# Router logits computed expert-major in PSUM quadrants and turned back per block, with a new pacing of loads, statistics and projection work in the first phase

A Trainium2 kernel in Tile, reviewed for correctness before it was run.

## The reference

~~~python
import numpy as np
import jax
import jax.numpy as jnp
def _softmax(x, axis=-1):
    return jax.nn.softmax(x, axis=axis)
def _gelu(x):
    return jax.nn.gelu(x, approximate=True)
def _silu(x):
    return jax.nn.silu(x)
def _sigmoid(x):
    return jax.nn.sigmoid(x)
def _layernorm(x, axis=-1, eps=1e-05):
    m = jnp.mean(x, axis=axis, keepdims=True)
    v = jnp.var(x, axis=axis, keepdims=True)
    return (x - m) / jnp.sqrt(v + eps)
def _scatter_add(tgt, idx, src, axis=0):
    return tgt.at[idx].add(src)
def _segment_sum(src, seg, n):
    return jax.ops.segment_sum(src, seg, n)
kernel_name = 'mk_recurrent_d1_jaxref_r4_b70172'
def setup_inputs(seed: int=0):
    np.random.seed(seed)
    _w = jnp.asarray
    def _L0_attn_setup():
        import jax, jax.numpy as jnp
        import numpy as np
        NUM_HEADS = 16
        key = jax.random.key(seed)
        ks = jax.random.split(key, 11)
        B, S, D = (4, 256, 256)
        M = 128
        hd = D // NUM_HEADS
        s = 0.02
        return {'x': jax.random.normal(ks[0], (B, S, D), jnp.float32), 'Wq': jax.random.normal(ks[1], (D, D), jnp.float32) * s, 'bq': jax.random.normal(ks[2], (D,), jnp.float32) * s, 'Wk': jax.random.normal(ks[3], (D, D), jnp.float32) * s, 'bk': jax.random.normal(ks[4], (D,), jnp.float32) * s, 'Wv': jax.random.normal(ks[5], (D, D), jnp.float32) * s, 'bv': jax.random.normal(ks[6], (D,), jnp.float32) * s, 'Wo': jax.random.normal(ks[7], (D, D), jnp.float32) * s, 'bo': jax.random.normal(ks[8], (D,), jnp.float32) * s, 'rel_k': jax.random.normal(ks[9], (2 * M + 1, hd), jnp.float32), 'rel_v': jax.random.normal(ks[10], (2 * M + 1, hd), jnp.float32)}
    _L0_attn_in = _L0_attn_setup()
    def _L0_ffn_setup():
        import jax, jax.numpy as jnp
        import numpy as np
        D = 256
        H = 1024
        E = 8
        B, N = (2, 512)
        key = jax.random.key(seed)
        ks = jax.random.split(key, 5)
        x = jax.random.normal(ks[0], (B, N, D), dtype=jnp.float32)
        W1 = jax.random.normal(ks[1], (E, D, H), dtype=jnp.float32) / np.sqrt(D)
        W2 = jax.random.normal(ks[2], (E, H, D), dtype=jnp.float32) / np.sqrt(H)
        Wg = jax.random.normal(ks[3], (D, E), dtype=jnp.float32) / np.sqrt(D)
        bg = jax.random.normal(ks[4], (E,), dtype=jnp.float32) * 0.01
        return {'x': x, 'W1': W1, 'W2': W2, 'Wg': Wg, 'bg': bg}
    _L0_ffn_in = _L0_ffn_setup()
    _d = {'L0_attn_x': _L0_attn_in['x'], 'L0_attn_Wq': _L0_attn_in['Wq'], 'L0_attn_bq': _L0_attn_in['bq'], 'L0_attn_Wk': _L0_attn_in['Wk'], 'L0_attn_bk': _L0_attn_in['bk'], 'L0_attn_Wv': _L0_attn_in['Wv'], 'L0_attn_bv': _L0_attn_in['bv'], 'L0_attn_Wo': _L0_attn_in['Wo'], 'L0_attn_bo': _L0_attn_in['bo'], 'L0_attn_rel_k': _L0_attn_in['rel_k'], 'L0_attn_rel_v': _L0_attn_in['rel_v'], 'L0_ffn_W1': _L0_ffn_in['W1'], 'L0_ffn_W2': _L0_ffn_in['W2'], 'L0_ffn_Wg': _L0_ffn_in['Wg'], 'L0_ffn_bg': _L0_ffn_in['bg']}
    _x0 = _d['L0_attn_x']
    _d['L0_attn_x'] = jax.random.normal(jax.random.fold_in(jax.random.key(seed), 1), (2, 2048, 256), dtype=_x0.dtype)
    del _x0
    return _d
def reference(L0_attn_x, L0_attn_Wq, L0_attn_bq, L0_attn_Wk, L0_attn_bk, L0_attn_Wv, L0_attn_bv, L0_attn_Wo, L0_attn_bo, L0_attn_rel_k, L0_attn_rel_v, L0_ffn_W1, L0_ffn_W2, L0_ffn_Wg, L0_ffn_bg):
    def _L0_attn_ref(x, Wq, bq, Wk, bk, Wv, bv, Wo, bo, rel_k, rel_v):
        import jax, jax.numpy as jnp
        import numpy as np
        NUM_HEADS = 16
        B, S, D = x.shape
        H = NUM_HEADS
        hd = D // H
        M = (rel_k.shape[0] - 1) // 2
        def proj(W, b):
            return (x @ W.T + b).reshape(B, S, H, hd).transpose(0, 2, 1, 3)
        q = proj(Wq, bq)
        k = proj(Wk, bk)
        v = proj(Wv, bv)
        r = jnp.arange(S)
        idx = jnp.clip(r[None, :] - r[:, None], -M, M) + M
        rpk = rel_k[idx]
        rpv = rel_v[idx]
        content = jnp.einsum('bhqd,bhkd->bhqk', q, k)
        relative = jnp.einsum('bhqd,qkd->bhqk', q, rpk)
        scores = (content + relative) / jnp.sqrt(jnp.float32(hd))
        w = jax.nn.softmax(scores, axis=-1)
        out = jnp.einsum('bhqk,bhkd->bhqd', w, v) + jnp.einsum('bhqk,qkd->bhqd', w, rpv)
        out = out.transpose(0, 2, 1, 3).reshape(B, S, D)
        return out @ Wo.T + bo
    def _L0_ffn_ref(x, W1, W2, Wg, bg):
        import jax, jax.numpy as jnp
        import numpy as np
        D = 256
        H = 1024
        E = 8
        B, N = (2, 512)
        b, n, d = x.shape
        e = Wg.shape[1]
        xf = x.reshape(b * n, d)
        logits = xf @ Wg + bg
        one_hot = jax.nn.one_hot(jnp.argmax(logits, axis=-1), e, dtype=x.dtype)
        h = jax.nn.gelu(jnp.einsum('td,edh->eth', xf, W1), approximate=True)
        y = jnp.einsum('eth,ehd->etd', h, W2)
        out = jnp.einsum('etd,te->td', y, one_hot)
        return out.reshape(b, n, d)
    x = L0_attn_x
    xn = _layernorm(x, axis=-1)
    s = _L0_attn_ref(xn, L0_attn_Wq, L0_attn_bq, L0_attn_Wk, L0_attn_bk, L0_attn_Wv, L0_attn_bv, L0_attn_Wo, L0_attn_bo, L0_attn_rel_k, L0_attn_rel_v)
    g = _silu(_L0_ffn_ref(xn, L0_ffn_W1, L0_ffn_W2, L0_ffn_Wg, L0_ffn_bg))
    x = x + s * g
    return x
_drawn_inputs = setup_inputs
def setup_inputs(seed=0):
    import zlib
    import numpy as np
    out = dict(_drawn_inputs(seed))
    spreads = {}
    factors = {'L0_attn_Wq': 4.998,
     'L0_attn_bq': 8.0,
     'L0_attn_Wk': 8.0,
     'L0_attn_bk': 64.0,
     'L0_attn_Wv': 8.0,
     'L0_attn_bv': 25.07,
     'L0_attn_bo': 7.984,
     'L0_attn_rel_k': 4.4,
     'L0_ffn_bg': 7.518}
    for name, (base, spread) in spreads.items():
        noise = np.random.default_rng([zlib.crc32(name.encode()), seed]).standard_normal(out[name].shape)
        drawn = base * np.exp(spread * noise) if base else spread * noise
        out[name] = jnp.asarray(drawn.astype(out[name].dtype))
    for name, factor in factors.items():
        out[name] = (out[name] * factor).astype(out[name].dtype)
    return out
~~~

## The kernel before

This version passed the check below.

Parts that the change does not touch are left out, as marked.

~~~python
from contextlib import ExitStack
import concourse.bass as bass
import concourse.tile as tile
from concourse import mybir
from concourse._compat import with_exitstack
from concourse.masks import make_identity
F32 = mybir.dt.float32
I32 = mybir.dt.int32
AF = mybir.ActivationFunctionType
ALU = mybir.AluOpType
AX = mybir.AxisListType
PSUM = bass.MemoryType.PSUM
DRAM = bass.MemoryType.DRAM
P = 128
HEADS = 16
HD = 16
HG = 4
NG = HEADS // HG
ONE = 30
RIGHT = 31
SUM = 16
MASS = 17
VW = MASS + 1
LOW = -3.0e38
GREATEST = 1e20
EPS = 1e-5
TB = 512
TE = 256
@with_exitstack
def attn_moe_gate_kernel(
# ... lines 31 to 47 left out
    w2: bass.AP,
    wg: bass.AP,
    bg: bass.AP,
    out: bass.AP,
):
    nc = tc.nc
    B, S, D = x.shape
    T = B * S
    E, _, H = w1.shape
    ND, NH, NT = D // P, H // P, T // P
    NC, NQ = S // P, S // TB
    CB = TB // P
    xf = x.flatten_outer_dims()
    of = out.flatten_outer_dims()
    const = ctx.enter_context(tc.tile_pool(name="const", bufs=1))
    dram = ctx.enter_context(tc.tile_pool(name="dram", bufs=1, space=DRAM))
    NE = T // TE + E - 1
    NUSE = NE - 4
    AE = TE // P
    NB = NE * AE
    NCH = B * NG * NC
    NU = NCH // CB
    NI = T // TB
    xn_d = dram.tile([T, D], F32, name="xn_d")
    NL = NI // 2
    xT_d = dram.tile([(NI - NL) * P, ND * TB], F32, name="xT_d")
    gate_d = dram.tile([P, NT * D], F32, name="gate_d")
    ys_d = dram.tile([NE * TE, D], F32, name="ys_d")
    q_d = dram.tile([HEADS * 32, T], F32, name="q_d")
    k_d = dram.tile([D, T], F32, name="k_d")
    v_d = dram.tile([NI * P, NG * CB * HG * VW], F32, name="v_d")
    qr_d = [dram.tile([P, HG * TB], F32, name=f"qr_d{n}") for n in range(3)]
    def load(name, shape, src, pool=const):
        t = pool.tile(shape, F32, name=name)
        nc.gpsimd.dma_start(out=t, in_=src)
        return t
    ident = const.tile([P, P], F32, name="ident")
    eps_t = const.tile([P, 1], F32, name="eps_t")
    wg_t = const.tile([P, ND, E], F32, name="wg_t")
    bg_t = const.tile([P, E], F32, name="bg_t")
    rank = const.tile([P, E], F32, name="rank")
    rve = const.tile([P, 2, HD], F32, name="rve")
    slot = const.tile([P, NT], I32, name="slot")
    token = const.tile([P, NB], I32, name="token")
    expert = const.tile([P, NE], I32, name="expert")
    filled = const.tile([P, 1], I32, name="filled")
    bq_t = const.tile([P, ND], F32, name="bq_t")
    bk_t = const.tile([P, ND], F32, name="bk_t")
    rights = [const.tile([P, HEADS], F32, name=f"right{a}") for a in range(ND)]
    vdiff = const.tile([P, HD], F32, name="vdiff")
    rel0 = const.tile([P, 1], F32, name="rel0")
    q_homes = [const.tile([P, TB], F32, name=f"qh{n}") for n in range(3)]
    k_homes = [const.tile([P, S], F32, name=f"kT{n}") for n in range(2)]
    stat = const.tile([P, NCH, HG, 2], F32, name="stat")
    sums = const.tile([P, NU, CB, HG], F32, name="sums")
    zeros = const.tile([P, HG, P], F32, name="zeros")
    shifts = [const.tile([P, HG, 32], F32, name=f"shift{n}") for n in range(2 * CB)]
    feeding = ExitStack()
    feed = feeding.enter_context(tc.tile_pool(name="feed", bufs=2, side="right"))
    q_heads = q_d.rearrange("(h r) t -> h r t", r=32)
    def head_rows(a, r0, r1, cols):
        n = HEADS // ND
        return q_heads[a * n : (a + 1) * n, r0:r1, cols]
    def get_weights(i, pool):
        e = nc.sync.value_load(expert[0:1, i : i + 1], min_val=0, max_val=E - 1)
        w1_t = pool.tile([P, ND, H], F32, name="w1_t")
# ... lines 114 to 116 left out
        w2_t = pool.tile([P, NH, D], F32, name="w2_t")
        nc.sync.dma_start(
            out=w2_t, in_=w2[bass.ds(e, 1), :, :].rearrange("o (k p) d -> p (o k) d", p=P)
        )
        return w1_t, w2_t
    def get_tokens(i, pool):
        xs = pool.tile([P, AE, D], F32, name="xs")
        for a in range(AE):
# ... lines 125 to 130 left out
            )
        return xs
    with ExitStack() as own:
        ln1 = own.enter_context(tc.tile_pool(name="ln1", bufs=1))
        prp = own.enter_context(tc.tile_pool(name="proj", bufs=2))
        lnps = own.enter_context(tc.tile_pool(name="lnps", bufs=3, space=PSUM))
        lgps = own.enter_context(tc.tile_pool(name="lgps", bufs=1, space=PSUM))
        pps = own.enter_context(tc.tile_pool(name="pps", bufs=4, space=PSUM))
        lnx = own.enter_context(ExitStack())
        lnp = lnx.enter_context(tc.tile_pool(name="ln", bufs=4))
        xtp = lnx.enter_context(tc.tile_pool(name="xt", bufs=6))
        order = own.enter_context(ExitStack())
        order.enter_context(tc.manual_schedule())
        xts = {}
        def get_x(i):
            xts[i] = xtp.tile([P, CB, D], F32, name="xt")
            if i == 0:
                for c in range(CB):
                    eng = nc.scalar if c % 2 else nc.sync
                    eng.dma_start(out=xts[i][:, c, :], in_=xf[c * P : (c + 1) * P, :])
                return
            nc.sync.dma_start(
                out=xts[i], in_=xf[i * TB : (i + 1) * TB, :].rearrange("(c p) d -> p c d", p=P)
            )
        for i in range(6):
            get_x(i)
            if i == 0:
                nc.scalar.dma_start(out=wg_t, in_=wg.rearrange("(k p) e -> p k e", p=P))
                nc.scalar.dma_start(out=bg_t, in_=bg.partition_broadcast(P))
        make_identity(nc, ident)
        nc.vector.memset(eps_t, EPS)
        for e in range(E):
# ... lines 163 to 169 left out
        bvl = load("bvl", [P, HEADS, HD], bv.partition_broadcast(P), ln1)
        nc.gpsimd.dma_start(out=rve, in_=relv_ends.partition_broadcast(P))
        xnT = ln1.tile([P, ND, T], F32, name="xnT")
        plog = lgps.tile([P, NT, E], F32, name="plog")
        before = ln1.tile([P, P], F32, name="before")
        ones = ln1.tile([P, P], F32, name="ones")
        begin = ln1.tile([P, NE], F32, name="begin")
        place = ln1.tile([P, P], I32, name="place")
        placef = ln1.tile([P, P], F32, name="placef")
        number = ln1.tile([P, NT], I32, name="number")
        numberf = ln1.tile([P, NT], F32, name="numberf")
        right = ln1.tile([P, HEADS], F32, name="right")
        vts = [ln1.tile([P, NG, CB, HG, VW], F32, name=f"vt{n}") for n in range(2)]
        first = ln1.tile([P, E], F32, name="first")
        stats = {}
        def take_stats(i):
            st = lnp.tile([P, CB, 6], F32, name="st")
            mv = lnp.tile([P, CB, 2], F32, name="mv")
            for c in range(CB):
                nc.vector.bn_stats(out=st[:, c, :], in_=xts[i][:, c, :])
                nc.vector.bn_aggr(out=mv[:, c, :], in_=st[:, c, :])
            sd = lnp.tile([P, CB], F32, name="sd")
            nc.scalar.activation(sd, mv[:, :, 1], AF.Sqrt, bias=eps_t)
            stats[i] = mv, sd
        def normalise(i):
            mv, sd = stats.pop(i)
            xt = xts.pop(i)
            rs = lnp.tile([P, CB], F32, name="rs")
            nc.vector.reciprocal(rs, sd)
            xn = lnp.tile([P, CB, D], F32, name="xn")
# ... lines 200 to 207 left out
            for k in range(ND):
                ps = lnps.tile([P, CB, P], F32, name="tps")
                for c in range(CB):
                    nc.tensor.transpose(ps[:, c, :], xn[:, c, k * P : (k + 1) * P], ident)
                nc.scalar.copy(
                    xnT[:, k, i * TB : (i + 1) * TB], ps.rearrange("p c q -> p (c q)")
                )
        def logits(i):
            for t in range(i * CB, (i + 1) * CB):
                for k in range(ND):
                    nc.tensor.matmul(
                        plog[:, t, :],
                        lhsT=xnT[:, k, t * P : (t + 1) * P],
                        rhs=wg_t[:, k, :],
                        start=(k == 0),
                        stop=(k == ND - 1),
                    )
        qs = {}
        def project(i, w, a, bias, scale, dst, name):
            cols = slice(i * TB, (i + 1) * TB)
            ps = pps.tile([P, TB], F32, name="pp")
            for k in range(ND):
                nc.tensor.matmul(
                    ps,
                    lhsT=w[:, k, a * P : (a + 1) * P],
                    rhs=xnT[:, k, cols],
                    start=(k == 0),
                    stop=(k == ND - 1),
                )
            t = prp.tile([P, TB], F32, name=name)
            nc.scalar.activation(t, ps, AF.Identity, bias=bias[:, a : a + 1], scale=scale)
            nc.sync.dma_start(out=dst(a, cols), in_=t)
            return t
        def to_queries(a, cols):
            return head_rows(a, 0, HD, cols)
        def to_keys_d(a, cols):
            return k_d[a * P : (a + 1) * P, cols]
        def queries(i, a):
            qs[i, a] = project(i, wq_t, a, bq_t, HD**-0.5, to_queries, f"q{a}")
        def keys(i, a):
            project(i, wk_t, a, bk_t, 1.0, to_keys_d, f"k{a}")
        def right_rows(i):
            cols = slice(i * TB, (i + 1) * TB)
            ps = pps.tile([HEADS, TB], F32, name="pp")
            for a in range(ND):
                nc.tensor.matmul(
                    ps, lhsT=rights[a], rhs=qs.pop((i, a)), start=(a == 0), stop=(a == ND - 1)
                )
            rt = prp.tile([HEADS, TB], F32, name="rt")
            nc.scalar.copy(rt, ps)
            nc.sync.dma_start(out=q_heads[:, RIGHT, cols], in_=rt)
        def values_of(i, half):
            vt = vts[i % 2]
            ps = pps.tile([P, 2, HEADS, HD], F32, name="pp")
            for c in range(2):
                t0 = i * TB + (2 * half + c) * P
                for k in range(ND):
                    nc.tensor.matmul(
                        ps[:, c, :, :],
                        lhsT=xnT[:, k, t0 : t0 + P],
                        rhs=wv_t[:, k, :],
                        start=(k == 0),
                        stop=(k == ND - 1),
                    )
            for c in range(2):
                nc.vector.tensor_tensor(
                    vt[:, :, 2 * half + c, :, :HD],
                    ps[:, c, :, :].rearrange("p (g j) x -> p g j x", j=HG),
                    bvl.rearrange("p (g j) x -> p g j x", j=HG),
                    ALU.add,
                )
            if half == 1:
# ... lines 280 to 283 left out
        for i in range(NL):
# ... lines 285 to 287 left out
            if not 0 < i < 3:
                pieces, later = pieces + later, []
        def work_pieces(n):
            for what, *args in pieces[:n]:
                what(*args)
            del pieces[:n]
        wo_t = const.tile([P, ND, D], F32, name="wo_t")
        bo_t = const.tile([P, D], F32, name="bo_t")
        relk_t = const.tile([P, TB], F32, name="relk_t")
        rvd = const.tile([P, 2, 32], F32, name="rvd")
        ones_r = ln1.tile([P, 1], F32, name="ones_r")
        def set_up():
# ... lines 300 to 304 left out
            nc.gpsimd.dma_start(out=rvd[:, :, :HD], in_=relv.rearrange("(a p) d -> p a d", p=P))
        take_stats(0)
        for i in range(NI):
            if i + 6 < NI:
                get_x(i + 6)
            if i > 0 and i + 1 < NI:
                take_stats(i + 1)
            normalise(i)
            if i == 0:
                take_stats(1)
            if i == 1:
                nc.vector.tensor_scalar(bq_t, bq_t, HD**-0.5, None, ALU.mult)
                nc.vector.tensor_scalar(bk_t, bk_t, rkc[:, 0:1], None, ALU.add)
                nc.vector.tensor_tensor(
                    right, rkc[:, 1:2].to_broadcast([P, HEADS]),
                    rkc[:, 0:1].to_broadcast([P, HEADS]), ALU.subtract,
                )
                for a in range(ND):
# ... lines 323 to 337 left out
                nc.gpsimd.iota(
                    begin, pattern=[[TE, NE]], base=0, channel_multiplier=0,
                    allow_small_or_imprecise_dtypes=True,
                )
                nc.gpsimd.iota(place, pattern=[[1, P]], base=0, channel_multiplier=0)
                nc.gpsimd.iota(number, pattern=[[P, NT]], base=0, channel_multiplier=1)
                nc.vector.tensor_tensor(
                    bvl, bvl, rve[:, 0:1, :].to_broadcast([P, HEADS, HD]), ALU.add
                )
            if i > 0:
                logits(i - 1)
                work_pieces(1)
            if i > NL:
                n = i - 1 - NL
                nc.sync.dma_start(
                    out=xT_d[n * P : (n + 1) * P, :].rearrange("p (k t) -> p k t", k=ND),
                    in_=xnT[:, :, (i - 1) * TB : i * TB],
                )
            if i == 4:
                for vt in vts:
                    nc.gpsimd.memset(vt, 1.0)
                set_up()
        logits(NI - 1)
        work_pieces(1)
        nc.sync.dma_start(
            out=xT_d[(NI - 1 - NL) * P :, :].rearrange("p (k t) -> p k t", k=ND),
            in_=xnT[:, :, (NI - 1) * TB :],
        )
        lnx.close()
        lg = ln1.tile([P, NT, E], F32, name="lg")
        nc.vector.tensor_tensor(
            lg, plog, bg_t.unsqueeze(1).to_broadcast([P, NT, E]), ALU.add
        )
        top = ln1.tile([P, NT, 1], F32, name="top")
        nc.vector.tensor_reduce(top, lg, AX.X, ALU.max)
        key = ln1.tile([P, NT, E], F32, name="key")
        nc.vector.tensor_tensor(key, lg, top.to_broadcast([P, NT, E]), ALU.is_equal)
        nc.vector.tensor_tensor(
            key, key, rank.unsqueeze(1).to_broadcast([P, NT, E]), ALU.mult
        )
        top2 = ln1.tile([P, NT, 1], F32, name="top2")
        nc.vector.tensor_reduce(top2, key, AX.X, ALU.max)
        onehot = ln1.tile([P, NT, E], F32, name="onehot")
        nc.vector.tensor_tensor(onehot, key, top2.to_broadcast([P, NT, E]), ALU.is_equal)
        work_pieces(2)
        flat = onehot.rearrange("p t e -> p (t e)")
        pr = lnps.tile([P, NT, E], F32, name="tps")
        nc.tensor.matmul(pr.rearrange("p t e -> p (t e)"), lhsT=before, rhs=flat, start=True, stop=True)
        pt = lnps.tile([P, NT, E], F32, name="tps")
        nc.tensor.matmul(pt.rearrange("p t e -> p (t e)"), lhsT=ones, rhs=flat, start=True, stop=True)
        tot = ln1.tile([P, NT, E], F32, name="tot")
        nc.vector.tensor_copy(tot, pt)
        run = tot
        step = 1
        while step < NT:
            nxt = ln1.tile([P, NT, E], F32, name=f"run{step}")
            nc.vector.tensor_copy(nxt[:, :step, :], run[:, :step, :])
            nc.vector.tensor_tensor(nxt[:, step:, :], run[:, step:, :], run[:, : NT - step, :], ALU.add)
            run, step = nxt, step * 2
        ni = ln1.tile([P, E], I32, name="ni")
        nc.vector.tensor_scalar(ni, run[:, NT - 1, :], float(TE - 1), None, ALU.add)
        bits = TE.bit_length() - 1
        nc.vector.tensor_scalar(ni, ni, bits, bits, ALU.arith_shift_right, ALU.logical_shift_left)
        ends = ln1.tile([P, E], F32, name="ends")
        nc.vector.tensor_copy(ends, ni)
        nc.vector.memset(first[:, 0:1], 0.0)
        for e in range(1, E):
            nc.vector.tensor_copy(first[:, e : e + 1], ends[:, e - 1 : e])
            nc.vector.tensor_tensor(
                ends[:, e : e + 1], ends[:, e : e + 1], ends[:, e - 1 : e], ALU.add
            )
        at = ln1.tile([P, NT, E], F32, name="at")
        nc.vector.tensor_tensor(at, run, tot, ALU.subtract)
        nc.vector.tensor_tensor(at, pr, at, ALU.add)
        nc.vector.tensor_tensor(at, at, first.unsqueeze(1).to_broadcast([P, NT, E]), ALU.add)
        nc.vector.tensor_tensor(at, at, onehot, ALU.mult)
        slotf = ln1.tile([P, NT, 1], F32, name="slotf")
        nc.vector.tensor_reduce(slotf, at, AX.X, ALU.add)
        nc.vector.tensor_copy(slot, slotf[:, :, 0])
        tables = own.enter_context(tc.tile_pool(name="tables", bufs=1))
        nc.vector.tensor_copy(placef, place)
        nc.vector.tensor_copy(numberf, number)
        half = ln1.tile([P, NT], I32, name="half")
        blockf = ln1.tile([P, NT, 1], F32, name="blockf")
        nc.vector.tensor_scalar(half, slot, 7, None, ALU.arith_shift_right)
        nc.vector.tensor_copy(blockf[:, :, 0], half)
        spot = ln1.tile([P, NT, 1], F32, name="spot")
# ... lines 425 to 427 left out
        inblock = tables.tile([P, NT, NB], F32, name="inblock")
        nc.vector.tensor_tensor(
            inblock,
            placef[:, :NB].unsqueeze(1).to_broadcast([P, NT, NB]),
            blockf.to_broadcast([P, NT, NB]),
            ALU.is_equal,
        )
        nc.vector.tensor_tensor(
            inblock, inblock, numberf.unsqueeze(2).to_broadcast([P, NT, NB]), ALU.mult
        )
        atplace = tables.tile([P, NT, P], F32, name="atplace")
        ptok = lnps.tile([P, P], F32, name="tps")
        for i in range(NI):
            ts = slice(i * CB, (i + 1) * CB)
            nc.vector.tensor_tensor(
                atplace[:, ts, :],
                placef.unsqueeze(1).to_broadcast([P, CB, P]),
                spot[:, ts, :].to_broadcast([P, CB, P]),
                ALU.is_equal,
            )
        over = ln1.tile([P, NE, E], F32, name="over")
        nc.vector.tensor_tensor(
            over,
            ends.unsqueeze(1).to_broadcast([P, NE, E]),
            begin.unsqueeze(2).to_broadcast([P, NE, E]),
            ALU.is_le,
        )
        expf = ln1.tile([P, NE, 1], F32, name="expf")
        nc.vector.tensor_reduce(expf, over, AX.X, ALU.add)
        nc.vector.tensor_scalar(expert, expf[:, :, 0], float(E - 1), None, ALU.min)
        nc.vector.tensor_copy(filled, ends[:, E - 1 : E])
        for t in k_homes:
            nc.vector.tensor_copy(t, ones_r.to_broadcast([P, S]))
        nc.vector.tensor_tensor(vdiff, rve[:, 1, :], rve[:, 0, :], ALU.subtract)
        nc.vector.tensor_copy(rel0, relk_t[:, 0:1])
        nc.vector.tensor_scalar(relk_t, relk_t, rel0, None, ALU.subtract)
        nc.vector.tensor_tensor(
            rvd[:, :, :HD], rvd[:, :, :HD], rve[:, 0:1, :].to_broadcast([P, 2, HD]), ALU.subtract
        )
        work_pieces(13)
        for t in range(NT):
            nc.tensor.matmul(
                ptok[:NB, :], lhsT=inblock[:, t, :], rhs=atplace[:, t, :], start=(t == 0),
                stop=(t == NT - 1),
            )
        tokb = ln1.tile([P, P], F32, name="tokb")
        nc.vector.tensor_copy(tokb[:NB, :], ptok[:NB, :])
        work_pieces(1)
        ps = lnps.tile([P, NB], F32, name="tps")
        nc.tensor.transpose(ps, tokb[:NB, :], ident[:NB, :NB])
        nc.vector.tensor_copy(token, ps)
        inputs = [get_tokens(i, feed) for i in range(2)]
# ... lines 480 to 482 left out
        for z in shifts:
            nc.gpsimd.memset(z, 0.0)
        work_pieces(len(pieces))
        for z in qr_d:
            nc.sync.dma_start(out=z.rearrange("p (j r) -> p j r", r=TB)[:, :, :P], in_=zeros)
# ... lines 488 to 492 left out
    accp = ctx.enter_context(tc.tile_pool(name="sacc", bufs=1))
    outp = ctx.enter_context(tc.tile_pool(name="outp", bufs=2))
    late = {}
    def load_late(part):
        if part == 0:
            tiles = [outp.tile([P, ND, D], F32, name=n) for n in ("gt", "gt", "xo", "xo")]
# ... lines 499 to 501 left out
            xT = accp.tile([P, S // P, D], F32, name="sacc").rearrange("p c d -> p (c d)")
            xT = xT[:, : (NI - NL) * ND * TB]
            late["xT"] = xT.rearrange("p (i k t) -> p i k t", k=ND, t=TB)
        if part < 3:
            w = (wq, wk, wv)[part]
            nc.sync.dma_start(out=late["w"][part], in_=w.rearrange("(k p) m -> p k m", p=P))
            return
        n = part - 3
        nc.sync.dma_start(
# ... lines 511 to 513 left out
    def work(tiles, weights, inputs, feed):
        with (
            tc.tile_pool(name="hid", bufs=2, reuse_waits="tile") as hidp,
            tc.tile_pool(name="xps", bufs=2, space=PSUM) as xps,
            tc.tile_pool(name="hps", bufs=4, space=PSUM) as hps,
            tc.tile_pool(name="yps", bufs=2, space=PSUM) as yps,
            tc.manual_schedule(),
        ):
            def turn(xs):
                ps = xps.tile([P, ND, TE], F32, name="xp")
                for k in range(ND):
                    for a in range(AE):
                        nc.tensor.transpose(
                            ps[:, k, a * P : (a + 1) * P], xs[:, a, k * P : (k + 1) * P], ident
                        )
                xsT = hidp.tile([P, ND, TE], F32, name="xsT")
                nc.vector.tensor_copy(xsT, ps)
                return xsT
            if not inputs:
                inputs = [get_tokens(i, feed) for i in tiles[:2]]
                weights = [get_weights(i, feed) for i in tiles[:2]]
            xsT = turn(inputs.pop(0))
            for n, i in enumerate(tiles):
                if 1 <= n <= NI and tiles[0] == 0:
                    for a in range(ND):
                        rows = (HEADS // ND) * (RIGHT - HD)
# ... lines 540 to 544 left out
                hT = hidp.tile([P, NH, TE], F32, name="hT")
                for h in range(0, NH, 2):
                    ps = hps.tile([P, 2, TE], F32, name="hp")
                    for m in range(2):
                        for k in range(ND):
                            nc.tensor.matmul(
                                ps[:, m, :],
                                lhsT=w1_t[:, k, (h + m) * P : (h + m + 1) * P],
# ... lines 553 to 561 left out
                yp = yps.tile([P, AE, D], F32, name="yp")
                for a in range(AE):
                    for h in range(NH):
                        nc.tensor.matmul(
                            yp[:, a, :],
                            lhsT=hT[:, h, a * P : (a + 1) * P],
# ... lines 568 to 571 left out
                if n + 2 < len(tiles):
                    weights.append(get_weights(tiles[n + 2], feed))
                if tiles[0] == 0 and 8 <= n < 11 + NI - NL:
                    load_late(n - 8)
                ys = hidp.tile([P, AE, D], F32, name="ys")
# ... lines 577 to 583 left out
    with tc.If(slots > NUSE * TE):
        with tc.tile_pool(name="feed2", bufs=2) as feed2:
            work(list(range(NUSE, NE)), [], [], feed2)
    def chunk(c):
        return slice(c * P, (c + 1) * P)
    def attention(again):
        with ExitStack() as own:
            _attention(own, again)
    def _attention(own, again):
        exps = own.enter_context(tc.tile_pool(name="exps", bufs=18))
        gop = own.enter_context(tc.tile_pool(name="gout", bufs=3))
        gpp = own.enter_context(tc.tile_pool(name="gprod", bufs=2))
        vtp = own.enter_context(tc.tile_pool(name="vt", bufs=2))
        kvp = own.enter_context(tc.tile_pool(name="kv", bufs=2))
        qrp = own.enter_context(tc.tile_pool(name="qr", bufs=2))
        rp = own.enter_context(tc.tile_pool(name="r", bufs=3))
        bandp = own.enter_context(tc.tile_pool(name="band", bufs=2))
        wrtp = own.enter_context(tc.tile_pool(name="wrt", bufs=1))
        smp = own.enter_context(tc.tile_pool(name="small", bufs=2))
        finp = own.enter_context(tc.tile_pool(name="fin", bufs=2))
        onp = own.enter_context(tc.tile_pool(name="on", bufs=5))
        scr = own.enter_context(tc.tile_pool(name="scr", bufs=3, space=DRAM))
        sps = own.enter_context(tc.tile_pool(name="sps", bufs=5, space=PSUM))
        avps = own.enter_context(tc.tile_pool(name="avps", bufs=1, space=PSUM))
        mps = own.enter_context(tc.tile_pool(name="mps", bufs=2, space=PSUM))
        own.enter_context(tc.manual_schedule())
        groups, units, chunks, accs, turned = {}, {}, {}, {}, {}
        def load_q(U):
            G, u = divmod(U, NQ)
            b, g = divmod(G, NG)
            q = q_homes[U % 3]
            t0 = b * S + u * TB
            nc.sync.dma_start(out=q, in_=q_d[g * P : (g + 1) * P, t0 : t0 + TB])
            units[U] = {"G": G, "c0": u * CB, "q": q}
        def load_kv(G, part):
            b, g = divmod(G, NG)
            if part == 0:
                v = kvp.tile([P, NC, HG, VW], F32, name="v")
                groups[G] = {"kT": k_homes[G % 2], "v": v}
            if part < HG:
# ... lines 624 to 627 left out
                )
                return
            i, w = part - HG, CB * HG * VW
            n = b * NQ + i
# ... lines 632 to 636 left out
        def late_rows(i, n, a):
            cols = slice((NL + i) * TB, (NL + i + 1) * TB)
            w = late["w"][n]
            ps = sps.tile([P, TB], F32, name="sp")
            for k in range(ND):
                nc.tensor.matmul(
                    ps, lhsT=w[:, k, a * P : (a + 1) * P], rhs=late["xT"][:, i, k, :],
                    start=(k == 0), stop=(k == ND - 1),
                )
            t = exps.tile([P, TB], F32, name="ex")
            bias, scale = ((bq_t, HD**-0.5), (bk_t, 1.0))[n]
            nc.scalar.activation(t, ps, AF.Identity, bias=bias[:, a : a + 1], scale=scale)
            dst = k_d[a * P : (a + 1) * P, cols] if n else head_rows(a, 0, HD, cols)
            nc.scalar.dma_start(out=dst, in_=t)
            if n == 0:
                lateq[i, a] = t
        def late_right(i):
            cols = slice((NL + i) * TB, (NL + i + 1) * TB)
            ps = sps.tile([P, TB], F32, name="sp")
            for a in range(ND):
                nc.tensor.matmul(
                    ps[:HEADS, :], lhsT=rights[a], rhs=lateq.pop((i, a)), start=(a == 0),
                    stop=(a == ND - 1),
                )
            rt = exps.tile([P, TB], F32, name="ex")
            nc.scalar.copy(rt[:HEADS, :], ps[:HEADS, :])
            nc.scalar.dma_start(out=q_heads[:, RIGHT, cols], in_=rt[:HEADS, :])
        def late_values(i, half):
            vt = vtp.tile([P, NG, 2, HG, VW], F32, name="vt")
            nc.gpsimd.memset(vt, 1.0)
            if (i, half) == (0, 0):
                nc.vector.tensor_tensor(
                    late["bvl"], late["bvl"], rve[:, 0:1, :].to_broadcast([P, HEADS, HD]), ALU.add
                )
            ps = sps.tile([P, 2, NG, HG, HD], F32, name="sp")
            for c in range(2):
                t0 = (2 * half + c) * P
                for k in range(ND):
                    nc.tensor.matmul(
                        ps[:, c, :, :, :].rearrange("p g j x -> p (g j x)"),
                        lhsT=late["xT"][:, i, k, t0 : t0 + P],
                        rhs=late["w"][2][:, k, :],
                        start=(k == 0),
                        stop=(k == ND - 1),
                    )
            for c in range(2):
                nc.vector.tensor_tensor(
                    vt[:, :, c, :, :HD],
                    ps[:, c, :, :, :],
                    late["bvl"].rearrange("p (g j) x -> p g j x", j=HG),
                    ALU.add,
                )
            late["v"].append((i, half, vt))
# ... lines 690 to 700 left out
        late_pieces = []
        for i in range(NI - NL):
            late_pieces += [(late_rows, i, 0, 0), (late_rows, i, 0, 1)]
            late_pieces += [(late_rows, i, 1, 0), (late_rows, i, 1, 1)]
            late_pieces += [(late_right, i), (late_values, i, 0), (late_values, i, 1)]
        gates = {}
        def gate(t, stage):
            if stage == 0:
                gates[t] = gop.tile([P, D], F32, name="yt")
# ... lines 710 to 714 left out
                )
                return
            if stage == 2:
                nc.sync.dma_start(out=gate_d[:, t * D : (t + 1) * D], in_=gates.pop(t))
                return
            yt = gates[t]
            gt = gates[t] = gpp.tile([P, D], F32, name="gt2")
            nc.scalar.activation(gt, yt, AF.Tanh, scale=0.5)
            nc.gpsimd.tensor_scalar(gt, gt, 0.5, 0.5, ALU.mult, ALU.add)
            nc.gpsimd.tensor_tensor(gt, gt, yt, ALU.mult)
        def chunk_of(n):
            if n not in chunks:
                un = units[n // CB]
                c = un["c0"] + n % CB
                lo, hi = max(c - 1, 0), min(c + 2, NC)
                far = [(a, True) for a in range(lo)] + [(a, False) for a in range(hi, NC)]
                chunks[n] = {
                    "un": un, "gr": groups[un["G"]], "c": c, "i": n % CB, "lo": lo, "hi": hi,
                    "f0": lo - c + 1, "f1": hi - c + 1, "far": far,
                }
            return chunks[n]
        def off_band(n):
            ch = chunk_of(n)
            q, kT, i = ch["un"]["q"], ch["gr"]["kT"], ch["i"]
            banks = -(-len(ch["far"]) // CB)
            most = smp.tile([P, HG, CB], F32, name="most")
            for s in range(banks):
                keys = ch["far"][s * CB : (s + 1) * CB]
                for j in range(HG):
                    ps = sps.tile([P, TB], F32, name="sp")
                    to = 0
                    for left in (True, False):
                        these = [a for a, side in keys if side == left]
                        if these:
                            rows, w = RIGHT if left else RIGHT + 1, len(these) * P
                            nc.tensor.matmul(
                                ps[:, to : to + w],
                                lhsT=q[32 * j : 32 * j + rows, chunk(i)],
                                rhs=kT[32 * j : 32 * j + rows, these[0] * P : these[0] * P + w],
                                start=True,
                                stop=True,
                            )
                            to += w
                    nc.vector.tensor_reduce(most[:, j, s : s + 1], ps[:, :to], AX.X, ALU.max)
            nc.vector.tensor_reduce(stat[:, n, :, 1:2], most[:, :, :banks], AX.X, ALU.max)
        def rel_scores(n, j):
            ch = chunk_of(n)
            if "qr" not in ch:
                ch["qr"] = qrp.tile([P, 2, HG, 3 * P], F32, name="qr")
                chunk_of(n + 1)["qr"] = ch["qr"]
            ps = sps.tile([P, TB], F32, name="sp")
            for x in range(2):
                nc.tensor.matmul(
                    ps[:, 2 * x * P : 2 * (x + 1) * P],
                    lhsT=ch["un"]["q"][32 * j : 32 * j + 32, chunk(ch["i"] + x)],
                    rhs=relk_t[32 * j : 32 * j + 32, P : 3 * P],
                    start=True,
                    stop=True,
                )
# ... lines 774 to 778 left out
        def to_keys(n):
# ... lines 780 to 786 left out
            ch["r"] = rp.tile([P, HG, 3 * P], F32, name="r")
# ... lines 788 to 793 left out
        def band_scores(n, j):
# ... lines 795 to 797 left out
            ps = sps.tile([P, TB], F32, name="sp")
# ... lines 799 to 824 left out
        def band_weights(n, heads):
# ... lines 826 to 840 left out
            d = scr.tile([P, HG * 3 * P], F32, name="w_d")
            nc.gpsimd.dma_start(out=d, in_=r.rearrange("p j k -> p (j k)"))
            if f1 == 3:
                ch["wm"] = wrtp.tile([P, HG, P], F32, name="wm")
# ... lines 845 to 850 left out
            ch["wr"] = bandp.tile([P, HG, 2 * P], F32, name="wr")
# ... lines 852 to 855 left out
        def put_shifts(U):
            ps = mps.tile([P, TB], F32, name="mp")
# ... lines 858 to 862 left out
        def turn_band(n, part):
# ... lines 864 to 868 left out
            if part == 0:
                ch["wt"] = bandp.tile([P, HG * 3, P], F32, name="wt")
            ps = mps.tile([P, HG, P], F32, name="mp")
# ... lines 872 to 878 left out
        def turn_rel(n, pair):
            ch = chunk_of(n)
            if pair == 0:
                ch["wrt"] = wrtp.tile([P, HG, 2, P], F32, name="wrt")
            ps = mps.tile([P, 2, 2, P], F32, name="mp")
# ... lines 884 to 891 left out
        def band_values(n):
# ... lines 893 to 895 left out
            if ch["i"] == 0:
                un["band"] = bandp.tile([P, TB], F32, name="band")
            ps = mps.tile([P, P], F32, name="mp")
            def add(lhsT, rhs, start=False, stop=False):
                for j in range(HG):
                    w = lhsT(j)
# ... lines 902 to 931 left out
        def far_scores(U, tile_, j, exs):
# ... lines 933 to 935 left out
            ps = sps.tile([P, TB], F32, name="sp")
# ... lines 937 to 944 left out
            def drain():
                exs[j] = exps.tile([P, TB], F32, name="ex")
# ... lines 947 to 962 left out
        def open_values(U):
            units[U]["av"] = avps.tile([P, TB], F32, name="av")
            nc.vector.memset(units[U]["av"], 0.0)
        def close_values(U):
            un = units[U]
            un["o"] = finp.tile([P, TB], F32, name="o")
# ... lines 969 to 980 left out
        def finish(U, stage):
# ... lines 982 to 984 left out
            if stage == 0:
                ps = mps.tile([P, CB, HG, 32], F32, name="mp")
# ... lines 987 to 990 left out
                rec = smp.tile([P, CB, HG], F32, name="rec")
                nc.vector.reciprocal(rec, ps[:, :, :, SUM])
                right = smp.tile([P, CB, HG], F32, name="rights")
# ... lines 994 to 997 left out
                if g % 2 == 0:
                    turned[b, c0] = onp.tile([P, CB, 2, HG, HD], F32, name="on")
# ... lines 1000 to 1006 left out
                more = smp.tile(wide, F32, name="more")
# ... lines 1008 to 1014 left out
            if g == NG - 1 and stage < 2 and U < NU - 1:
                load_end(U, stage, [outp.tile([P, 2, D], F32, name=x) for x in ("gt", "xo")])
            if stage == 0 or g % 2 == 0:
                return
            if stage == 1:
                on = turned.pop((b, c0))
                ps = mps.tile([P, TB], F32, name="mp")
# ... lines 1022 to 1029 left out
            if g == 1 and c == 0:
                accs[b] = accp.tile([P, NC, D], F32, name="sacc")
            ps = mps.tile([P, 2, D], F32, name="mp")
# ... lines 1033 to 1095 left out
        while n < NCH or values or any(queues) or n <= NCH + 2 * CB + 1:
# ... lines 1097 to 1148 left out
            if n == NCH + 1:
                homes = qrp.tile([P, 2, HG, 3 * P], F32, name="qr").rearrange("p x j r -> p (x j r)")
# ... lines 1151 to 1196 left out
    with (
        tc.tile_pool(name="flag", bufs=1) as fp,
        tc.tile_pool(name="flagps", bufs=1, space=PSUM) as fps,
    ):
        most = fp.tile([P, 1], F32, name="most")
        nc.vector.tensor_reduce(most, sums.rearrange("p u c j -> p (u c j)"), AX.X, ALU.max)
        least = fp.tile([P, 1], F32, name="least")
        nc.vector.tensor_scalar(least, most, GREATEST, None, ALU.is_lt)
        every = fp.tile([P, P], F32, name="every")
        nc.gpsimd.memset(every, 1.0)
        ps = fps.tile([P, 1], F32, name="count")
        nc.tensor.matmul(ps, lhsT=every, rhs=least, start=True, stop=True)
        flag = const.tile([P, 1], I32, name="flag")
# ... lines 1210 to 1213 left out
def _layout(i):
    import numpy as np
    a = {k[3:]: np.asarray(v) for k, v in i.items()}
    D = a["attn_x"].shape[-1]
# ... lines 1218 to 1223 left out
    return {
# ... lines 1225 to 1234 left out
        "relk_cols": np.tile(rk[[0, -1]].T, (P // HD, 1)),
# ... lines 1236 to 1243 left out
def kernel(**inputs):
# ... lines 1245 to 1249 left out
    for name, a in _layout(inputs).items():
        a = np.ascontiguousarray(a)
        arrays[f"in_{name}_dram"] = a
        args[name] = nc.dram_tensor(
            f"in_{name}_dram", a.shape, mybir.dt.from_np(a.dtype), kind="ExternalInput"
        ).ap()
    args["out"] = nc.dram_tensor("out_0_dram", args["x"].shape, F32, kind="ExternalOutput").ap()
# ... lines 1257 to 1261 left out
~~~

## The change

The router weights become the stationary operand, padded to 32 columns. The four 128-token chunks of a 512-token block then fill the four PSUM quadrants of one bank, and one transpose per block returns tokens to partitions. The bias add moves into each block, so no whole-table add remains after the loop. Projection pieces are issued between the logits and their transpose to cover the ScalarE copy, two per trip instead of one. The second x block is loaded in four chunks on two queues, and the third block's statistics are taken after the block before it is normalised.

~~~diff
--- before.py
+++ after.py
@@ -82,9 +82,9 @@
         nc.gpsimd.dma_start(out=t, in_=src)
         return t
     ident = const.tile([P, P], F32, name="ident")
     eps_t = const.tile([P, 1], F32, name="eps_t")
-    wg_t = const.tile([P, ND, E], F32, name="wg_t")
+    wg_t = const.tile([P, ND, 32], F32, name="wg_t")
     bg_t = const.tile([P, E], F32, name="bg_t")
     rank = const.tile([P, E], F32, name="rank")
     rve = const.tile([P, 2, HD], F32, name="rve")
     slot = const.tile([P, NT], I32, name="slot")
@@ -143,20 +143,22 @@
         order.enter_context(tc.manual_schedule())
         xts = {}
         def get_x(i):
             xts[i] = xtp.tile([P, CB, D], F32, name="xt")
-            if i == 0:
+            if i < 2:
                 for c in range(CB):
+                    t0 = i * TB + c * P
                     eng = nc.scalar if c % 2 else nc.sync
-                    eng.dma_start(out=xts[i][:, c, :], in_=xf[c * P : (c + 1) * P, :])
+                    eng.dma_start(out=xts[i][:, c, :], in_=xf[t0 : t0 + P, :])
                 return
             nc.sync.dma_start(
                 out=xts[i], in_=xf[i * TB : (i + 1) * TB, :].rearrange("(c p) d -> p c d", p=P)
             )
+        nc.vector.memset(wg_t, 0.0)
         for i in range(6):
             get_x(i)
-            if i == 0:
-                nc.scalar.dma_start(out=wg_t, in_=wg.rearrange("(k p) e -> p k e", p=P))
+            if i == 1:
+                nc.scalar.dma_start(out=wg_t[:, :, :E], in_=wg.rearrange("(k p) e -> p k e", p=P))
                 nc.scalar.dma_start(out=bg_t, in_=bg.partition_broadcast(P))
         make_identity(nc, ident)
         nc.vector.memset(eps_t, EPS)
         for e in range(E):
@@ -169,9 +171,9 @@
         wv_t = load("wv_t", [P, ND, D], wv.rearrange("(k p) m -> p k m", p=P), ln1)
         bvl = load("bvl", [P, HEADS, HD], bv.partition_broadcast(P), ln1)
         nc.gpsimd.dma_start(out=rve, in_=relv_ends.partition_broadcast(P))
         xnT = ln1.tile([P, ND, T], F32, name="xnT")
-        plog = lgps.tile([P, NT, E], F32, name="plog")
+        lg = ln1.tile([P, NT, E], F32, name="lg")
         before = ln1.tile([P, P], F32, name="before")
         ones = ln1.tile([P, P], F32, name="ones")
         begin = ln1.tile([P, NE], F32, name="begin")
         place = ln1.tile([P, P], I32, name="place")
@@ -212,17 +214,31 @@
                 nc.scalar.copy(
                     xnT[:, k, i * TB : (i + 1) * TB], ps.rearrange("p c q -> p (c q)")
                 )
         def logits(i):
-            for t in range(i * CB, (i + 1) * CB):
-                for k in range(ND):
+            ps = lgps.tile([P, 2, P], F32, name="plog")
+            for k in range(ND):
+                for c in range(CB):
+                    t = i * CB + c
                     nc.tensor.matmul(
-                        plog[:, t, :],
-                        lhsT=xnT[:, k, t * P : (t + 1) * P],
-                        rhs=wg_t[:, k, :],
+                        ps[32 * c : 32 * c + 32, 0, :],
+                        lhsT=wg_t[:, k, :],
+                        rhs=xnT[:, k, t * P : (t + 1) * P],
                         start=(k == 0),
                         stop=(k == ND - 1),
+                        skip_group_check=True,
                     )
+            lt = prp.tile([P, P], F32, name="lt")
+            nc.scalar.copy(lt, ps[:, 0, :])
+            return ps, lt
+        def turn_logits(i, ps, lt):
+            nc.tensor.transpose(ps[:, 1, :], lt, ident)
+            nc.vector.tensor_tensor(
+                lg[:, i * CB : (i + 1) * CB, :],
+                ps[:, 1, :].rearrange("p (c e) -> p c e", c=CB)[:, :, :E],
+                bg_t.unsqueeze(1).to_broadcast([P, CB, E]),
+                ALU.add,
+            )
         qs = {}
         def project(i, w, a, bias, scale, dst, name):
             cols = slice(i * TB, (i + 1) * TB)
             ps = pps.tile([P, TB], F32, name="pp")
@@ -306,13 +322,13 @@
         take_stats(0)
         for i in range(NI):
             if i + 6 < NI:
                 get_x(i + 6)
-            if i > 0 and i + 1 < NI:
+            if i > 1 and i + 1 < NI:
                 take_stats(i + 1)
             normalise(i)
-            if i == 0:
-                take_stats(1)
+            if i < 2:
+                take_stats(i + 1)
             if i == 1:
                 nc.vector.tensor_scalar(bq_t, bq_t, HD**-0.5, None, ALU.mult)
                 nc.vector.tensor_scalar(bk_t, bk_t, rkc[:, 0:1], None, ALU.add)
                 nc.vector.tensor_tensor(
@@ -344,10 +360,11 @@
                 nc.vector.tensor_tensor(
                     bvl, bvl, rve[:, 0:1, :].to_broadcast([P, HEADS, HD]), ALU.add
                 )
             if i > 0:
-                logits(i - 1)
-                work_pieces(1)
+                turned = logits(i - 1)
+                work_pieces(1 if i == 1 else 2)
+                turn_logits(i - 1, *turned)
             if i > NL:
                 n = i - 1 - NL
                 nc.sync.dma_start(
                     out=xT_d[n * P : (n + 1) * P, :].rearrange("p (k t) -> p k t", k=ND),
@@ -356,19 +373,16 @@
             if i == 4:
                 for vt in vts:
                     nc.gpsimd.memset(vt, 1.0)
                 set_up()
-        logits(NI - 1)
+        turned = logits(NI - 1)
         work_pieces(1)
+        turn_logits(NI - 1, *turned)
         nc.sync.dma_start(
             out=xT_d[(NI - 1 - NL) * P :, :].rearrange("p (k t) -> p k t", k=ND),
             in_=xnT[:, :, (NI - 1) * TB :],
         )
         lnx.close()
-        lg = ln1.tile([P, NT, E], F32, name="lg")
-        nc.vector.tensor_tensor(
-            lg, plog, bg_t.unsqueeze(1).to_broadcast([P, NT, E]), ALU.add
-        )
         top = ln1.tile([P, NT, 1], F32, name="top")
         nc.vector.tensor_reduce(top, lg, AX.X, ALU.max)
         key = ln1.tile([P, NT, E], F32, name="key")
         nc.vector.tensor_tensor(key, lg, top.to_broadcast([P, NT, E]), ALU.is_equal)
@@ -463,9 +477,9 @@
         nc.vector.tensor_scalar(relk_t, relk_t, rel0, None, ALU.subtract)
         nc.vector.tensor_tensor(
             rvd[:, :, :HD], rvd[:, :, :HD], rve[:, 0:1, :].to_broadcast([P, 2, HD]), ALU.subtract
         )
-        work_pieces(13)
+        work_pieces(10)
         for t in range(NT):
             nc.tensor.matmul(
                 ptok[:NB, :], lhsT=inblock[:, t, :], rhs=atplace[:, t, :], start=(t == 0),
                 stop=(t == NT - 1),
~~~

## The check

The check is the build for the chip, then a run in the instruction-level simulator with its race detector on. The run must end, and the outputs must be finite and agree with the reference within bounds. The ways it can end:

A. it passes
B. a data race: two accesses to the same memory (SBUF, PSUM or DRAM) that nothing orders, a PSUM bank conflict among them
C. a semaphore race: a wait that different increments can meet, or an increment or clear that is not ordered with a wait and can change what the wait sees
D. deadlock or hang: instructions wait on each other for ever, whether the build finds the cycle, the simulator stops, or the run times out
E. NaN or inf turns up in an output or on the way
F. wrong values: finite, but they differ from the reference by more than the check allows
G. a read of memory that was never written or still holds another tile's data, or an access out of bounds
H. the build refuses the kernel: no space, an operand or instruction that the hardware rules do not allow, or a check of the builder such as low-precision accumulation
I. the chip stops the program with an error

## The review, before the run

**Logits bank.** `ps` is `[P, 2, P]` fp32, 1 KiB in one bank. Pools `lnps` 3, `lgps` 1 and `pps` 4 still make eight banks. With `k` outside `c`, four groups are open together, each in its own 32 partitions `ps[32 * c : 32 * c + 32, 0, :]`. The page "PSUM — Partial Sum Buffer" of the Trainium skill says a starting matmul clears written-bits per bank and quadrant, so `start=(k == 0)` for one `c` leaves the others alone. All 128 partitions are written before `nc.scalar.copy(lt, ps[:, 0, :])`. The transpose into half 1 needs `lt`, so it follows that read. The next block's tile waits for the VectorE add of the previous one, which is earlier in program order. Safe.

**Layout.** After the transpose, column `32*c + e` on partition p is expert e of token p in chunk c. The view `"p (c e) -> p c e"` cut to `:E` matches `lg[:, i * CB : (i + 1) * CB, :]`. `wg_t` is zeroed before the DMA fills `:E`, so the padding is finite. Safe.

**Loads and statistics.** `t0 = i * TB + c * P` gives the same rows as before. Statistics 1 and 2 are taken after `normalise(0)` and `normalise(1)`, and 3 to 7 before their predecessors. Each is taken once, before its `stats.pop`. Safe.

**Space.** `lt` adds 1 KiB and `wg_t` 192 bytes per partition. The first phase sums to about 206 of 213 thousand bytes. The attention phase, which keeps `const`, comes within a few hundred bytes of the limit by the visible tiles. A refusal is possible but not the main risk.

**Piece pacing against `vts`: the place that deserves the least trust.** Each of the `NL` = 4 blocks has seven pieces: two `queries`, two `keys`, one `right_rows`, two `values_of`. The list is built in lines partly not shown, but `if not 0 < i < 3: pieces, later = pieces + later, []` flushes at `i == 0`. All seven pieces of block 0 therefore appear to come first.

`values_of` writes only `vt[:, :, 2 * half + c, :, :HD]`, that is columns 0 to 15 of `VW` = 18. Columns `SUM` = 16 and `MASS` = 17 come from `nc.gpsimd.memset(vt, 1.0)`. That memset sits at the end of trip `i == 4`, after `work_pieces`, and the change leaves it there.

- Before, trips 1 to 4 issued one piece each, so four pieces preceded the memset. That version passed, so block 0's two `values_of` pieces must be among numbers 5 to 7.
- Now `work_pieces(1 if i == 1 else 2)` issues 1 + 2 + 2 + 2 = 7 pieces by trip 4, all ahead of the memset. In the natural order, pieces 6 and 7 are `values_of(0, 0)` and `values_of(0, 1)`, issued in trip 4 itself.

Tile keeps program order between these accesses, so the memset waits for the earlier ones. The `half == 1` branch appears to be the store to `v_d`, sending out `vts[0]` with columns 16 and 17 never written. `vts[0]` lies in `ln1`, and no earlier pool seems to have used those bytes, so the simulator holds NaN there. Attention for batch 0 reloads the rows as `v`, and column `SUM` feeds `nc.vector.reciprocal(rec, ps[:, :, :, SUM])`. The NaN would reach every output of that batch. Later blocks use `vts` after the memset and are fine.

Only an unseen list order that puts block 0's values after piece 7 would save it, and the flush at `i == 0` argues against that.

**Deadlock.** The PE order logits, pieces, transpose needs only ScalarE and VectorE drains that come earlier in their own queues. The total of 28 pieces is still drained by `work_pieces(len(pieces))`.

**E against G.** The root is a read of unwritten SBUF. The simulator marks such bytes only by filling them with NaN, so the complaint is more likely about NaN.

Chances: A 12%, B 2%, C 1%, D 2%, E 40%, F 5%, G 29%, H 8%, I 1%.
Forecast: E

## The result

The version read memory that it had not written, or went out of bounds.

~~~text
RuntimeError: Attempt to read data for sbuf tensor vt0_185 (id: 59) accessed memory that's partially uninitialized
~~~

## The repair

A later version passed the same check. Against the failing version:

~~~diff
--- before.py
+++ after.py
@@ -364,21 +364,22 @@
                 turned = logits(i - 1)
                 work_pieces(1 if i == 1 else 2)
                 turn_logits(i - 1, *turned)
             if i > NL:
                 n = i - 1 - NL
                 nc.sync.dma_start(
                     out=xT_d[n * P : (n + 1) * P, :].rearrange("p (k t) -> p k t", k=ND),
                     in_=xnT[:, :, (i - 1) * TB : i * TB],
                 )
-            if i == 4:
+            if i == 2:
                 for vt in vts:
                     nc.gpsimd.memset(vt, 1.0)
+            if i == 4:
                 set_up()
         turned = logits(NI - 1)
         work_pieces(1)
         turn_logits(NI - 1, *turned)
         nc.sync.dma_start(
             out=xT_d[(NI - 1 - NL) * P :, :].rearrange("p (k t) -> p k t", k=ND),
             in_=xnT[:, :, (NI - 1) * TB :],
         )
         lnx.close()
~~~

## Why

**The fault.** `values_of` fills only part of its staging tile. Its VectorE add writes `vt[:, :, 2 * half + c, :, :HD]`, which is columns 0 to 15 of `VW` = 18. Columns `SUM` = 16 and `MASS` = 17 get their ones only from `nc.gpsimd.memset(vt, 1.0)`. That memset stood under `if i == 4:` near the end of the trip, after the trip's `work_pieces`. The change raised the pace of the pieces and left the memset where it was.

**The count.** Pieces are issued under `if i > 0`.

- Before the change there was one per trip. Trips 1, 2, 3 and 4 put four pieces ahead of the memset, and that version passed.
- After the change, `work_pieces(1 if i == 1 else 2)` gives 1 + 2 + 2 + 2 = 7 pieces ahead of it.

Each of the first `NL` blocks makes seven pieces, judging by the functions defined: two `queries`, two `keys`, one `right_rows` and two `values_of`. The condition `if not 0 < i < 3` merges `later` into `pieces` at `i == 0`, so block 0's pieces come first.

The two runs bound the position as well. With four pieces ahead, no read of unwritten bytes occurred. So the storing piece did not precede the memset. A half-0 `values_of` ahead of the memset, with the storing piece behind it, would have lost its sums to the ones, and the outputs agreed. With seven ahead, the read occurred. So both of block 0's `values_of` pieces lie among numbers 5 to 7. If half 0 comes first, as the store under `half == 1` suggests, the piece that ends block 0's values is number 6 or 7 and is issued in trip 4.

**The message.** Block 0 uses `vts[0 % 2]`, and the tool names `vt0_185`, described as "partially uninitialized". That fits: each partition has `NG*CB*HG` = 64 groups of 18 values, of which 16 are written and two are not, so 128 of 1,152 values were never written. The reader is most likely the store to `v_d` under `if half == 1:`. Its lines are left out, but `v_d` has rows of `NG * CB * HG * VW` values, the size of one `vt`. The run stopped at this read, before any value could travel into attention.

**The repair.** The line that cures it is `if i == 2:` in front of the memset loop. At the end of trip 2, 1 + 2 = 3 pieces have been issued, fewer than the four that the passing earlier version allowed. Block 0's values therefore follow the memset in program order, and Tile orders the accesses. Later `values_of` calls rewrite only `:HD`, so the ones in columns 16 and 17 last for every later use of the two tiles. This is a real cure: the missing data is now written before it is read.

The new `if i == 4:` in front of `set_up()` only keeps that call in its old trip and has no part in the cure. The quadrant logits, the padded `wg_t`, the split second load and the moved statistics stay unchanged in the version that passed, so they did not cause the failure.

**Not settled.** The message does not name the instruction. The exact order of the seven pieces is in lines left out, so the exact positions of the two `values_of` pieces within 5 to 7 are not fixed.

## On a chip

It would do harm on a chip: by the reading above, the code stores columns 16 and 17 of block 0 with whatever SBUF held, and column `SUM` later feeds `nc.vector.reciprocal(rec, ps[:, :, :, SUM])`, so the softmax denominators of batch 0 would normally come out wrong. Nothing in the lines shown would stop it or report it. This rests on the code; no chip run is shown.

## The review in hindsight

The review found the cause and the place: it counted "1 + 2 + 2 + 2 = 7 pieces by trip 4, all ahead of the memset", saw that `:HD` leaves columns 16 and 17 unwritten, and named `vts[0]`. The decisive step was to set the new number of pieces against a memset tied to a fixed trip, with the earlier version's four pieces as the lower bound.

It then chose E where the result was G. The step that went wrong is "The simulator marks such bytes only by filling them with NaN, so the complaint is more likely about NaN." The word "only" was assumed. The review's own chain puts a read of never-written bytes first and the NaN in an output several steps later. For the question of what fails first, that order favoured the read.

## What to carry to other kernels

When a change makes a loop take more items per trip from a work list, recount every one-time initialisation that is pinned to a trip number, and find which items now run before it. Look first for tiles that are filled in part by each item and read whole, since their constant columns depend on that initialisation. If a passing earlier version fixes how many items may safely precede the initialisation, compare the new count with that number.
